# A change to a kernel

A Trainium2 kernel in raw Bass. Each change is traced through the code before it is run; then its result is given, and at the end why.

## The inputs

From the reference program:

~~~python
kernel_name = 'mk_seq_postln_d1_jaxref_r4_444ed0'
_drawn_inputs = setup_inputs
def setup_inputs(seed: int=0):
    np.random.seed(seed)
    _w = jnp.asarray
    def _L0_attn_setup():
        import jax, jax.numpy as jnp
        import numpy as np
        STAGES = 3
        CAUSAL = True
        def sine_positional_encoding(T, D, dtype=jnp.float32):
            pos = jnp.arange(T, dtype=dtype)[:, None]
            i = jnp.arange(D)[None, :]
            angle = pos / jnp.power(jnp.asarray(10000.0, dtype), (2 * (i // 2)).astype(dtype) / D)
            return jnp.where(i % 2 == 0, jnp.sin(angle), jnp.cos(angle))
        key = jax.random.key(seed)
        kX, kWp, kbp, kWf, kbf = jax.random.split(key, 5)
        B, T, D = (4, 1024, 256)
        X = jax.random.normal(kX, (B, T, D), dtype=jnp.float32)
        Wp = jax.random.normal(kWp, (D, (STAGES + 1) * D), dtype=jnp.float32) / np.sqrt(D)
        bp = jnp.zeros(((STAGES + 1) * D,), dtype=jnp.float32)
        Wf = jax.random.normal(kWf, (D, STAGES * D), dtype=jnp.float32) / np.sqrt(D)
        bf = jnp.zeros((STAGES * D,), dtype=jnp.float32)
        return {'X': X, 'Wp': Wp, 'bp': bp, 'Wf': Wf, 'bf': bf}
    _L0_attn_in = _L0_attn_setup()
    def _L0_ffn_setup():
        import jax, jax.numpy as jnp
        import numpy as np
        DIM = 256
        HIDDEN = 768
        SCALE = 1.0 / 127.0
        def _dequant(w_int, dtype):
            return w_int.astype(dtype) * jnp.asarray(SCALE, dtype)
        key = jax.random.key(seed)
        k_x, k_g, k_u, k_d = jax.random.split(key, 4)
        x = jax.random.normal(k_x, (4, 512, DIM), dtype=jnp.float32)
        w_gate = jax.random.randint(k_g, (HIDDEN, DIM), -127, 128, dtype=jnp.int32)
        w_up = jax.random.randint(k_u, (HIDDEN, DIM), -127, 128, dtype=jnp.int32)
        w_down = jax.random.randint(k_d, (DIM, HIDDEN), -127, 128, dtype=jnp.int32)
        return {'x': x, 'w_gate': w_gate, 'w_up': w_up, 'w_down': w_down}
    _L0_ffn_in = _L0_ffn_setup()
    _d = {'L0_attn_X': _L0_attn_in['X'], 'L0_attn_Wp': _L0_attn_in['Wp'], 'L0_attn_bp': _L0_attn_in['bp'], 'L0_attn_Wf': _L0_attn_in['Wf'], 'L0_attn_bf': _L0_attn_in['bf'], 'L0_ffn_w_gate': _L0_ffn_in['w_gate'], 'L0_ffn_w_up': _L0_ffn_in['w_up'], 'L0_ffn_w_down': _L0_ffn_in['w_down']}
    _x0 = _d['L0_attn_X']
    _d['L0_attn_X'] = jax.random.normal(jax.random.fold_in(jax.random.key(seed), 1), (4, 2048, 256), dtype=_x0.dtype)
    del _x0
    return _d
def setup_inputs(seed=0):
    import zlib
    import numpy as np
    out = dict(_drawn_inputs(seed))
    spreads = {'L0_attn_bp': (0.0, 0.1), 'L0_attn_bf': (0.0, 0.1)}
    factors = {}
    for name, (base, spread) in spreads.items():
        noise = np.random.default_rng([zlib.crc32(name.encode()), seed]).standard_normal(out[name].shape)
        drawn = base * np.exp(spread * noise) if base else spread * noise
        out[name] = jnp.asarray(drawn.astype(out[name].dtype))
    for name, factor in factors.items():
        out[name] = (out[name] * factor).astype(out[name].dtype)
    return out
~~~

## The kernel

This version passes the check below. Parts that the changes do not touch are left out, as marked.

~~~python
from contextlib import ExitStack
import numpy as np
import concourse.bass as bass
from concourse import mybir
F32 = mybir.dt.float32
F16 = mybir.dt.float16
I32 = mybir.dt.int32
F32R = mybir.dt.float32r
ALU = mybir.AluOpType
ACT = mybir.ActivationFunctionType
P = 128
NB, T, D = 4, 2048, 256
NS = 3
NA = T // P
NG, CG = 4, 64
W = NB * CG
KEEP = 47
NF = P // 2
NU = NS * NG
NE = NA - 1
# ... lines 21 to 26 stand in the diff
PBK = 4
KT = D // P
NL = 2 * P
HID = 768
HM = HID // P
NTOK = NB * P
# ... lines 33 to 35 left out
HS = 2.0 ** -2
QS = 1.0 / 127.0
def program(nc, XT, X, WP, BP, WF, BFC, BFR, POSR, CM, CB, EF, EI, ONES, IDENT, WGT, WUT, WDT, OUT):
    fscr_ap = nc.dram_tensor("filter_rows", [NS * D, NL * 2], F16).ap()
    gate_ap = nc.dram_tensor("gates", [NS, NA, P, NG * W], F32).ap()
    with ExitStack() as ctx:
        def sb(name, shape, dt=F32, scope=ctx):
            return scope.enter_context(nc.sbuf_tensor(name, shape, dt))
        def sem(name):
            return ctx.enter_context(nc.semaphore(name))
# ... lines 46 to 49 left out
        bank = [ctx.enter_context(nc.psum_tensor(f"bank{i}", [P, 512], F32)) for i in range(8)]
# ... lines 51 to 57 left out
        bst = sb("bst", [P, 2, NB, 6])
        mv = sb("mv", [P, 2, NB, 2])
        rs = sb("rs", [P, 2, NB])
        nb = sb("nb", [P, 2, NB])
        minus = sb("minus", [P, NB])
        mhalf = sb("mhalf", [P, NB])
        epst = sb("epst", [P, NB])
        tick = sb("tick", [P, 2])
        with ExitStack() as ffn:
            sg = sb("sg", [P, 3, NTOK], F32, ffn)
            hf = sb("hf", [P, 3, NTOK], F32, ffn)
            hh = sb("hh", [P, 2, HM, NTOK], F16, ffn)
            hl = sb("hl", [P, 2, HM, NTOK], F16, ffn)
            zz = sb("zz", [P, NB, D], F32, ffn)
            oo = sb("oo", [P, 2, NB, D], F32, ffn)
        ef = sb("ef", [P, NA, 2, P], F16)
        ei = sb("ei", [P, 2, T])
        wfx = sb("wfx", [P, NU, 2, CG])
        bfr = sb("bfr", [P, NS * D])
        prod = sb("prod", [P, 3, 2, W])
# ... lines 78 to 84 stand in the diff
            xl = sb("xl", [P, 2, KT, NTOK], F16, ffn)
            x1 = sb("x1", [P, 2, NB, D], F32, ffn)
            x1n = sb("x1n", [P, 3, NB, D], F32, ffn)
        xs = sb("xs", [P, XSS, 2, KT, P], F32R)
        bp = sb("bp", [P, (NS + 1) * D])
        posr = sb("posr", [P, 2, 2, P])
        bfc = sb("bfc", [P, NS * D // P])
# ... lines 92 to 98 stand in the diff
        yh1 = sb("yh1", [P, NA, W], F16)
        yl1 = sb("yl1", [P, NA, W], F16)
        with nc.sbuf_tensor("wps", [P, 2, KT, (NS + 1) * D], F32R) as wps:
            pass
        gate = sb("gate", [P, NA, W])
        yh, yl = (yh0, yh1), (yl0, yl1)
        junk = yl1[:, 0:NA // NSEG]
        wg = wq[:, 0].rearrange("p (k h) -> p k h", k=KT)
# ... lines 107 to 120 stand in the diff
        s_cm = sem("s_cm")
        c_done = sem("c_done")
# ... lines 123 to 125 left out
        f_hi = sem("f_hi")
        f_rows = sem("f_rows")
# ... lines 128 to 133 stand in the diff
        x_lo = sem("x_lo")
        proj_done = sem("proj_done")
        proj_used = sem("proj_used")
        g_out = [sem(f"g_out{k}") for k in range(2)]
# ... lines 138 to 140 left out
        gate_in = [sem(f"gate_in{k}") for k in range(4)]
# ... lines 142 to 151 left out
        mult_done = sem("mult_done")
        r_done = sem("r_done")
# ... lines 154 to 160 stand in the diff
        stats = sem("stats")
        mean_ready = sem("mean_ready")
        var_ready = sem("var_ready")
        neg_ready = sem("neg_ready")
        root_ready = sem("root_ready")
        rstd = sem("rstd")
# ... lines 167 to 172 left out
        u_done = sem("u_done")
        sg_ready = sem("sg_ready")
# ... lines 175 to 180 stand in the diff
        out_done = [sem(f"out_done{k}") for k in range(2)]
        xview = X.rearrange("b (a t) d -> t a b d", t=P)
        oview = OUT.rearrange("b (a t) d -> t a b d", t=P)
        w_src = [w[:, h * n:(h + 1) * n] for w, n in ((WGT, 1), (WUT, 1), (WDT, HM // 2)) for h in range(2)]
# ... lines 185 to 188 left out
        def unscale(u):
            return iscl[:, u % 3:u % 3 + 1].bitcast(F32)
        def slot(s):
# ... lines 192 to 204 left out
        def count2(k):
            return k * 2 + 3 if k + 2 < NA else NA + k
        with nc.Block() as block:
            @block.sync
            def _(sp):
                def load_x(m):
                    sp.dma_start(xt[:, m % XTS], XT[:, :, m % NA]).then_inc(xt_in[m % XTS], 16)
                def load_filter(s):
                    u, j = s // NSUB, s % NSUB
                    i, g = u // NG, u % NG
                    src = bass.AP(tensor=fscr_ap.tensor, offset=(i * D + g * CG + j * CS) * (2 * NL),
                                  ap=[[2, P], [2 * NL, CS], [1, 2 * P]])
                    sp.dma_start(toep[:, slot(s)], src).then_inc(toep_in[slot(s)], 16)
                def load_piece(q):
                    src = bass.AP(tensor=fscr_ap.tensor, offset=q * CQ * (2 * NL), ap=[[2, P], [2 * NL, CQ], [1, 2 * P]])
                    sp.dma_start(toep[:, 0, q % 2 * CQ:(q % 2 + 1) * CQ], src).then_inc(piece_in[q % 2], 16)
                def load_gate(u, q):
                    sp.dma_start(gate[:, 4 * q:4 * q + 4], gate_ap[u // NG, 4 * q:4 * q + 4, :, u % NG * W:(u % NG + 1) * W]
                                 .rearrange("a p w -> p a w")).then_inc(gate_in[q], 16)
# ... lines 224 to 233 stand in the diff
                sp.dma_start(bfc[:], BFC).then_inc(s_wf, 16)
                load_x(2)
                for m in range(2 * NA):
                    p, a = m // NA, m % NA
                    if m + XTS < 2 * NA:
                        sp.wait_ge(x_lo, NB * (m + 1))
                        load_x(m + XTS)
# ... lines 241 to 244 left out
                    if m == 8:
                        sp.wait_ge(f_stored, 16)
                        sp.wait_ge(wp_lo, 3)
                        load_piece(0)
                        load_piece(1)
                    if p == 1 and a in (3, 5, 6, 8, 9, 11):
                        q = (a - 3) // 3 * 2 + (a - 3) % 3 // 2
                        sp.wait_ge(toep_done, q + 1)
                        load_piece(q + 2)
# ... lines 254 to 279 stand in the diff
                        s = NSUB * (u + 1) + j
                        if s + TSLOT < NU * NSUB:
                            sp.wait_ge(toep_done, 2 * s + 2)
                            load_filter(s + TSLOT)
                        if u < NU - 1:
# ... lines 285 to 297 stand in the diff
                    load_rows(k + 2)
                for k in range(NA):
# ... lines 300 to 308 stand in the diff
                    p = n // NT
                    pe.wait_ge(x_lo, n + 1)
                    if n >= PBK:
                        pe.wait_ge(proj_used, n - PBK + 1)
                    for k in range(KT):
                        if n == 0:
                            pe.wait_ge(wp_lo, k + 1)
                        for q, (hx, hw) in enumerate(((0, 0), (0, 1), (1, 0))):
                            mm = pe.matmul(b_proj[n % PBK][:, :], xs[:, n % XSS, hx, k, :],
# ... lines 318 to 320 left out
                def state(u, k):
                    n = u * NE + k
                    e0 = k if turned(u // NG) else NA - 1 - k
                    if k == 0:
                        pe.wait_ge(yl_ready, NQ * (u + 1))
                    if n >= 1:
                        pe.wait_ge(mult_done, n)
                    for q, (e, v) in enumerate(((0, yh), (0, yl), (1, yh))):
                        mm = pe.matmul(b_state[:, 0:W], ef[:, e0, e, :], v[u % 2][:, k, :],
                                       start=(k == 0 and q == 0), stop=(k == NE - 1 and q == 2), skip_group_check=True)
                    mm.then_inc(st_done, 1)
                def toeplitz(u, q, part):
# ... lines 333 to 344 left out
                    for c in range(part * CQ // 2, (part + 1) * CQ // 2):
# ... lines 346 to 350 left out
                        mm = pe.matmul(dst, lag[:, 1], yh[u % 2][:, :, cols], start=False, stop=True)
                    if part == 1:
                        mm.then_inc(toep_done, 1)
                def norm(u):
                    pe.wait_ge(sq_done, NG * NSEG if u < NG else NG * NSEG + (u - NG + 1) * NSEG)
                    pe.matmul(b_norm[:, 0:NSEG], ones[:], nrm[:, u % NG, :],
# ... lines 357 to 369 stand in the diff
                    if k >= 1:
                        pe.wait_ge(xl_ready, k * KT)
                    for t in range(KT):
                        for b in range(NB):
                            mm = pe.transpose(b_t[t][:, b * P:(b + 1) * P], x1n[:, k % 3, b, t * P:(t + 1) * P], ident[:])
                        mm.then_inc(tr_done, 1)
                def ffn_up(k, m, wt, dst):
                    pe.wait_ge(xh_ready, k * KT + KT)
                    pe.wait_ge(xl_ready, k * KT + KT)
                    for t in range(KT):
                        for v in (xh, xl):
                            mm = pe.matmul(dst[:, :], wt[:, t, m * P:(m + 1) * P], v[:, k % 2, t, :],
# ... lines 382 to 391 left out
                def down(k):
                    pe.wait_ge(hh_ready, k * HM + HM)
                    pe.wait_ge(hl_ready, k * HM + HM)
                    pe.wait_ge(zz_ready, k * 2 + 1)
                    for b in range(NB):
                        for m in range(HM):
                            for h in (hh, hl):
                                mm = pe.matmul(b_d[b // 2][:, (b % 2) * D:(b % 2 + 1) * D],
                                               h[:, k % 2, m, b * P:(b + 1) * P], wd[:, m, :],
# ... lines 401 to 406 stand in the diff
                        pe.wait_ge(s_wf, 48)
                        for m in range(6):
                            for h in range(2):
                                mm = pe.matmul(bank[m // 3][:, m % 3 * P:(m % 3 + 1) * P], wf[:, h, m * P:(m + 1) * P],
                                               posr[:, turned(m // 2), h, :], start=(h == 0), stop=(h == 1))
                            mm.then_inc(f_done, 1)
                    if 14 <= n < 14 + NS:
# ... lines 414 to 416 left out
                        for r in range(2):
                            for h in range(2):
                                mm = pe.matmul(c_bank[i][:, r * D:(r + 1) * D], cm[:, h, r, :], wf[:, h, i * D:(i + 1) * D],
# ... lines 420 to 425 left out
                for n in range(NT):
# ... lines 427 to 432 left out
                    if n % 6 == 4 and 1 <= n // 6 <= NQ:
                        toeplitz(0, n // 6 - 1, 0)
# ... lines 435 to 442 stand in the diff
                            if k % 2:
                                toeplitz(u + 1, k // 2, 0)
                            elif k:
                                toeplitz(u + 1, k // 2 - 1, 1)
# ... lines 447 to 462 stand in the diff
                            pe.wait_ge(mult_done, NU * NE)
                            up_part(0, 1)
                        if k == 0 and u >= 1:
                            readout(u - 1, NA - 1)
                for k in range(NA):
                    for m in range(HM):
# ... lines 469 to 471 left out
                        if m == 1:
                            if k + 1 < NA:
# ... lines 474 to 488 stand in the diff
                    nc.scalar.activation(xs[:, n % XSS, 0], src, ACT.Copy).then_inc(x_hi, 1)
                def weights(ks, cols):
                    nc.scalar.activation(wps[:, 0, ks, cols], wp[:, ks, cols], ACT.Copy).then_inc(wp_hi, 1)
                def first_squares(s):
                    act.wait_ge(proj_used, NB * (2 * s + 2))
                    for g in range(NG):
                        if NG * s + g:
                            act.wait_ge(sq_done, NG * s + g)
                        nc.scalar.activation(junk, y[:, g, 2 * s:2 * s + 2, :], ACT.Square,
                                             accum_out=nrm[:, g, s:s + 1]).then_inc(sq_done, 1)
                def high(u, q):
# ... lines 500 to 508 left out
                    nc.scalar.activation(yh[u % 2][:, :, cols], y[:, u % NG, :, cols], ACT.Copy,
                                         scale=scale(u)).then_inc(yh_ready, 1)
                def evacuate(u, q):
                    m = u * NQ + q
                    act.wait_ge(toep_done, m + 1)
                    nc.scalar.activation(
                        y[:, u % NG, :, q * QW:(q + 1) * QW].rearrange("p a (c b) -> p c a b", b=NB),
# ... lines 516 to 527 stand in the diff
                    for t in range(KT):
                        nc.scalar.activation(xh[:, k % 2, t, :], b_t[t][:, :], ACT.Copy, scale=XS).then_inc(xh_ready, 1)
                def silu(k, m):
                    act.wait_ge(g_done, k * HM + m + 1)
                    if m >= 3 or k >= 1:
                        act.wait_ge(hf_ready, k * HM + m - 2)
                    nc.scalar.activation(sg[:, m % 3, :], b_g[m % 2][:, :], ACT.Silu, scale=QS / XS).then_inc(sg_ready, 1)
# ... lines 535 to 537 left out
                def normalise(dst, src, slot, b, done):
                    nc.scalar.activation(dst[:, b, :], src[:, b, :], ACT.Identity, bias=nb[:, slot, b:b + 1],
                                         scale=rs[:, slot, b:b + 1]).then_inc(done, 1)
                def norm1(k, parts):
                    act.wait_ge(rstd, k + 1 if k < 2 else count1(k - 2))
                    for b in parts:
                        normalise(x1n[:, k % 3], x1[:, k % 2], 0, b, x1n_ready)
                def norm2(k):
                    if k >= 2:
                        act.wait_ge(out_done[k % 2], k // 2 * 16)
# ... lines 548 to 564 stand in the diff
                        act.dma_start(cb[:], CB).then_inc(s_cm, 16)
                        act.dma_start(cm[:], CM).then_inc(s_cm, 16)
                    if n == 8:
                        act.wait_ge(f_zero, 1)
                        for m in range(6):
                            act.wait_ge(f_tmp, m + 1)
                            nc.scalar.activation(frow[:, m, taps(m), 0], ftmp[:, m * P:(m + 1) * P],
                                                 ACT.Copy).then_inc(f_hi, 1)
# ... lines 573 to 592 left out
                for u in range(NU + 1):
                    for k in range(NA):
                        if k % 2 and k < NA - 1 and u + 1 < NU:
                            high(u + 1, (k + 1) // 2)
                        if k == NA - 1 and u + 2 < NU:
                            high(u + 2, 0)
                        if k % 2 == 0 and k >= 2 and u + 1 < NU:
# ... lines 600 to 615 stand in the diff
                for k in range(NA):
# ... lines 617 to 623 left out
                    if k + 2 < NA and k >= 1:
                        act.wait_ge(zz_ready, k * 2 + 1)
                    for m in range(3, HM):
                        silu(k, m)
                        high_h(k, m - 1)
                        if m < HM - 1 and k + 2 < NA:
                            norm1(k + 2, range(2 * m - 6, 2 * m - 4))
# ... lines 631 to 637 stand in the diff
                    dve.wait_ge(wp_hi, count)
                    nc.vector.tensor_tensor(wps[:, 1, ks, cols], wp[:, ks, cols], wps[:, 0, ks, cols].bitcast(F32),
                                            ALU.subtract).then_inc(wp_lo, 1)
                def collect(n):
# ... lines 642 to 644 left out
                    if b == 0 and m >= 2:
                        dve.wait_ge(g_out[s], staged(m - 2) if m - 2 < NA else NA // 2 * 16 + ((m - 2 - NA) // 2 + 1) * 32)
                    dve.wait_ge(proj_done, n + 1)
                    if p == 0:
                        nc.vector.tensor_tensor(
                            y[:, :, a, :].rearrange("p g (c b) -> p g c b", b=NB)[:, :, :, b],
# ... lines 651 to 661 stand in the diff
                    nc.vector.tensor_reduce(total[:], b_norm[:, 0:NSEG], mybir.AxisListType.X,
                                            ALU.add).then_inc(norm_sum, 1)
                    dve.wait_ge(norm_sum, u + 1)
                    nc.vector.tensor_scalar(ebits[:], total[:].bitcast(I32), 24, None,
# ... lines 666 to 681 left out
                def coefficients(i):
# ... lines 683 to 685 left out
                    for r in range(2):
                        sign = r == 1 and turned(i)
                        nc.vector.scalar_tensor_tensor(
                            out=wfx[:, i * NG:(i + 1) * NG, r, :],
                            in0=bfr[:, i * D:(i + 1) * D].rearrange("p (g c) -> p g c", c=CG),
# ... lines 691 to 704 stand in the diff
                    dve.wait_ge(ys_ready, u * NQ + q + 1)
                    nc.vector.tensor_tensor(
                        yl[u % 2][:, :, cols], b_y[:, :].rearrange("p (a w) -> p a w", w=QW),
                        yh[u % 2][:, :, cols], ALU.subtract).then_inc(yl_ready, 1)
                def row_stats(src, slot, count):
                    for b in range(NB):
                        last = nc.vector.bn_stats(bst[:, slot, b, :], src[:, b, :])
# ... lines 712 to 719 left out
                def stats1(k, count):
                    dve.wait_ge(x1_ready, k + 1)
                    row_stats(x1[:, k % 2], 0, count)
                def low_x(k):
                    for t in range(KT):
                        dve.wait_ge(xh_ready, k * KT + t + 1)
                        nc.vector.scalar_tensor_tensor(out=xl[:, k % 2, t, :], in0=b_t[t][:, :], scalar=XS,
                                                       in1=xh[:, k % 2, t, :], op0=ALU.mult,
                                                       op1=ALU.subtract).then_inc(xl_ready, 1)
                def product(k, m):
                    dve.wait_ge(u_done, k * HM + m + 1)
                    dve.wait_ge(sg_ready, k * HM + m + 1)
                    if m >= 3 or k >= 1:
# ... lines 733 to 746 stand in the diff
                nc.vector.memset(minus[:], -1.0)
                nc.vector.memset(epst[:], EPS)
                nc.vector.memset(mhalf[:], -0.5).then_inc(const_ready, 1)
                dve.sem_inc(zz_ready, 1)
                dve.sem_inc(oo_ready, 1)
# ... lines 752 to 786 left out
                for u in range(NU + 1):
                    for k in range(NA):
# ... lines 789 to 805 stand in the diff
                    product(k, 1)
                    if k + 1 < NA:
                        low_x(k + 1)
                    if k + 2 < NA:
                        stats1(k + 2, count1(k))
                    if k >= 1:
# ... lines 812 to 846 stand in the diff
                                            ALU.subtract).then_inc(hl_ready, 1)
                pool.wait_ge(const_ready, 1)
                for n in range(2 * NT):
                    m, b = n // NB, n % NB
                    src = xt[:, m % XTS][:, :, b, ::-1] if n < NT else xt[:, m % XTS][:, :, b, :]
# ... lines 852 to 870 stand in the diff
                    low_h(k, 0)
                    low_h(k, 1)
                    if k + 2 < NA:
                        pool.wait_ge(x1n_ready, k * NB + 2 * NB)
                        root(0, count1(k))
                    if k + 3 < NA:
# ... lines 877 to 889 stand in the diff
    t = np.arange(T)
# ... lines 891 to 910 left out
    ei = np.stack([np.concatenate([cos, -sin], 1).T, np.concatenate([sin, cos], 1).T], 1).astype(np.float32)
# ... lines 912 to 916 left out
    posr, cm, cb, ef, ei = tables()
# ... lines 918 to 943 left out
~~~

## The check

Each version is built for the chip and then run in the instruction-level simulator with its race detector on. The run must end, and the outputs must be finite and agree with the reference within bounds. A version can fail by a data race, a semaphore race, a deadlock, NaN or inf, wrong values, a read of memory that it has not written, or a refusal by the build. The simulator fills memory that was never written with NaN and refuses most reads of bytes that still belong to an earlier tile.

## Change 1, to the kernel above

~~~diff
--- before.py
+++ after.py
@@ -21,6 +21,8 @@
 NQ, CQ = 8, 8
 QW = CQ * NB
 NSUB, CS = 4, 16
+NPAIR = NA // 2
+NGATE = NPAIR + 1
 TSLOT = 3
 XTS = 3
 XSS = 4
@@ -78,7 +80,7 @@
         xt = sb("xt", [P, XTS, KT, NB, P])
         with ExitStack() as ffn:
             ident = sb("ident", [P, P], F32, ffn)
-            wi = sb("wi", [P, 2, HID], I32, ffn)
+            wi = sb("wi", [P, 4, HID], I32, ffn)
             xr = sb("xr", [P, 2, NB, D], F32, ffn)
             wq = sb("wq", [P, 3, 2 * HID], F16, ffn)
             xh = sb("xh", [P, 2, KT, NTOK], F16, ffn)
@@ -92,7 +94,7 @@
         cb = sb("cb", [P, 4])
         cm = sb("cm", [P, 2, 2, P])
         wf = sb("wf", [P, 2, NS * D])
-        spare = sb("spare", [P, 512])
+        st0 = sb("st0", [P, 2, NG, W])
         yh0 = sb("yh0", [P, NA, W], F16)
         yl0 = sb("yl0", [P, NA, W], F16)
         toep = sb("toep", [P, TSLOT, CS, 2 * P], F16)
@@ -107,14 +109,14 @@
         wu = wq[:, 1].rearrange("p (k h) -> p k h", k=KT)
         wd = wq[:, 2].rearrange("p (k h) -> p k h", k=HM)
         wp = toep[:, 0].rearrange("p c l -> p (c l)").bitcast(F32).rearrange("p (k e) -> p k e", k=KT)
-        st = toep[:, 1:3].rearrange("p u c l -> p (u c l)").bitcast(F32).rearrange("p (n s g w) -> p n s g w", n=2, s=2, g=NG)
+        st = (st0, toep[:, 2].rearrange("p c l -> p (c l)").bitcast(F32).rearrange("p (s g w) -> p s g w", s=2, g=NG))
         frow = yl0[:].rearrange("p a w -> p (a w)")[:, 0:NS * D // P * NL * 2].rearrange("p (m l h) -> p m l h", h=2, l=NL)
         ftmp = yh1[:].rearrange("p a w -> p (a w)").bitcast(F32)[:, 0:NS * D]
         b_state, b_out, b_y, b_norm = bank[1], bank[4:6], bank[6], bank[7]
         b_proj = bank[2:6]
         b_t, b_g, b_u, b_d = (bank[0], bank[6]), (bank[7], bank[2]), (bank[3], bank[1]), (bank[4], bank[5])
         s_wf = sem("s_wf")
-        wp_in = sem("wp_in")
+        wp_in = [sem(f"wp_in{k}") for k in range(3)]
         bp_in = sem("bp_in")
         s_tab = sem("s_tab")
         s_ones = sem("s_ones")
@@ -128,6 +130,7 @@
         f_stored = sem("f_stored")
         wfx_ready = sem("wfx_ready")
         xt_in = [sem(f"xt_in{k}") for k in range(XTS)]
+        x0_in = [sem(f"x0_in{b}") for b in range(NB)]
         wp_hi = sem("wp_hi")
         wp_lo = sem("wp_lo")
         x_hi = sem("x_hi")
@@ -154,7 +157,7 @@
         z_done = sem("z_done")
         gated = sem("gated")
         id_in = sem("id_in")
-        w_in = [sem(f"w_in{k}") for k in range(2)]
+        w_in = [sem(f"w_in{k}") for k in range(4)]
         w_cast = sem("w_cast")
         xr_in = [sem(f"xr_in{k}") for k in range(2)]
         x1_ready = sem("x1_ready")
@@ -175,6 +178,8 @@
         hf_ready = sem("hf_ready")
         hh_ready = sem("hh_ready")
         hl_ready = sem("hl_ready")
+        hl_last = sem("hl_last")
+        oo_last = sem("oo_last")
         d_done = sem("d_done")
         zz_ready = sem("zz_ready")
         oo_ready = sem("oo_ready")
@@ -224,10 +229,12 @@
                 def load_rows(k):
                     sp.dma_start(xr[:, k % 2], xview[:, k]).then_inc(xr_in[k % 2], 16)
                 def load_weights(e):
-                    sp.dma_start(wi[:, e % 2].rearrange("p (k h) -> p k h", k=w_src[e].shape[1]), w_src[e]).then_inc(
-                        w_in[e % 2], 16)
-                load_x(0)
-                sp.wait_ge(wp_in, 16)
+                    sp.dma_start(wi[:, e % 4].rearrange("p (k h) -> p k h", k=w_src[e].shape[1]), w_src[e]).then_inc(
+                        w_in[e % 4], 16)
+                for b in range(NB):
+                    sp.dma_start(xt[:, 0, :, b], XT[:, :, 0, b]).then_inc(x0_in[b], 16)
+                sp.wait_ge(wp_in[0], 16)
+                sp.wait_ge(wp_in[1], 16)
                 load_x(1)
                 sp.dma_start(wf[:], WF).then_inc(s_wf, 16)
                 sp.dma_start(posr[:], POSR).then_inc(s_wf, 16)
@@ -254,26 +261,27 @@
                     if p == 1 and a in (12, 14):
                         sp.wait_ge(toep_done, NQ - 1 + (a - 12) // 2)
                         load_piece(NQ + (a - 12) // 2)
+                    if p == 1 and a == 13:
+                        load_filter(NSUB + 1)
                     sp.wait_ge(proj_used, NB * (m + 1))
                     if p == 0:
-                        sp.dma_start(gate_ap[1, a], st[:, m % 2, 0].rearrange("p g w -> p (g w)")).then_inc(g_out[m % 2], 16)
+                        sp.dma_start(gate_ap[1, a], st[m % 2][:, 0].rearrange("p g w -> p (g w)")).then_inc(g_out[m % 2], 16)
                     else:
                         for s in range(2):
-                            sp.dma_start(gate_ap[2 * s, a], st[:, m % 2, s].rearrange("p g w -> p (g w)")).then_inc(g_out[m % 2], 16)
-                sp.wait_ge(g_out[0], NA // 2 * 48)
+                            sp.dma_start(gate_ap[2 * s, a], st[m % 2][:, s].rearrange("p g w -> p (g w)")).then_inc(g_out[m % 2], 16)
                 sp.wait_ge(g_out[1], NA // 2 * 16 + 7 * 32)
                 load_gate(0, 0)
-                load_filter(NSUB + 1)
                 load_gate(0, 1)
-                load_gate(0, 2)
                 sp.wait_ge(g_out[1], NA // 2 * 48)
                 load_filter(NSUB + 2)
+                sp.wait_ge(g_out[0], NA // 2 * 48)
+                load_gate(0, 2)
                 load_gate(0, 3)
                 for u in range(NU):
                     if u == NU - 2:
                         load_rows(0)
-                        load_weights(0)
-                        load_weights(1)
+                        for e in range(4):
+                            load_weights(e)
                         load_rows(1)
                         sp.dma_start(ident[:], IDENT).then_inc(id_in, 16)
                     for j in range(4):
@@ -285,13 +293,18 @@
                             if u < NU - NG:
                                 sp.wait_ge(sq_done, NG * NSEG + u * NSEG + 2 * j + 2)
                             else:
-                                sp.wait_ge(gated, u * NA + 4 * j + 4)
+                                sp.wait_ge(gated, u * NGATE + 2 * j + 3)
                             load_gate(u + 1, j)
                 def store(k):
                     sp.wait_ge(oo_ready, k * NB + NB + 1)
                     sp.dma_start(oview[:, k], oo[:, k % 2]).then_inc(out_done[k % 2], 16)
-                for e in range(2, 6):
-                    sp.wait_ge(w_cast, e - 1)
+                def store_half(k, h):
+                    sp.wait_ge(oo_ready, k * NB + h + 3)
+                    if h:
+                        sp.wait_ge(oo_last, 1)
+                    sp.dma_start(oview[:, k, 2 * h:2 * h + 2], oo[:, k % 2, 2 * h:2 * h + 2]).then_inc(out_done[k % 2], 16)
+                for e in range(4, 6):
+                    sp.wait_ge(w_cast, e - 3)
                     load_weights(e)
                 for k in range(3):
                     sp.wait_ge(x1_ready, k + 1)
@@ -300,9 +313,12 @@
                     if k + 5 < NA:
                         sp.wait_ge(x1_ready, k + 4)
                         load_rows(k + 5)
-                    store(k)
+                    if k < NA - 1:
+                        store(k)
+                store_half(NA - 1, 0)
+                store_half(NA - 1, 1)
                 sp.wait_ge(out_done[0], NA // 2 * 16)
-                sp.wait_ge(out_done[1], NA // 2 * 16)
+                sp.wait_ge(out_done[1], NA // 2 * 16 + 16)
             @block.tensor
             def _(pe):
                 def project(n):
@@ -357,13 +373,15 @@
                               start=True, stop=True).then_inc(norm_done, 1)
                 def readout(u, a):
                     n = u * NE + a - 1
+                    m = u * NPAIR + (a - 1) // 2
                     e0 = NA - 1 - a if turned(u // NG) else a
-                    if n >= 2:
-                        pe.wait_ge(z_done, n - 1)
+                    half = (a - 1) % 2
+                    if half == 0 and m >= 2:
+                        pe.wait_ge(z_done, m - 1)
                     pe.wait_ge(mult_done, n + 1)
                     for h in range(2):
-                        mm = pe.matmul(b_out[n % 2][:, 0:W], ei[:, h, e0 * P:(e0 + 1) * P], prod[:, n % 3, h, :],
-                                       start=(h == 0), stop=(h == 1))
+                        mm = pe.matmul(b_out[m % 2][:, half * W:(half + 1) * W], ei[:, h, e0 * P:(e0 + 1) * P],
+                                       prod[:, n % 3, h, :], start=(h == 0), stop=(h == 1))
                     mm.then_inc(r_done, 1)
                 def transposes(k):
                     pe.wait_ge(x1n_ready, k * NB + NB)
@@ -401,6 +419,22 @@
                                                start=(m == 0 and h is hh), stop=(m == HM - 1 and h is hl))
                         if b % 2:
                             mm.then_inc(d_done, 1)
+                def down_last(k):
+                    pe.wait_ge(zz_ready, k * 2 + 1)
+                    for m in range(HM):
+                        pe.wait_ge(hh_ready, k * HM + m + 1)
+                        if m < HM - 1:
+                            pe.wait_ge(hl_ready, k * HM + m + 1)
+                        else:
+                            pe.wait_ge(hl_last, 1)
+                        for b in range(NB):
+                            for h in (hh, hl):
+                                mm = pe.matmul(b_d[b // 2][:, (b % 2) * D:(b % 2 + 1) * D],
+                                               h[:, k % 2, m, b * P:(b + 1) * P], wd[:, m, :],
+                                               start=(m == 0 and h is hh and b % 2 == 0),
+                                               stop=(m == HM - 1 and h is hl), skip_group_check=True)
+                            if m == HM - 1 and b % 2:
+                                mm.then_inc(d_done, 1)
                 for n in range(NT):
                     project(n)
                     if n == 5:
@@ -435,8 +469,6 @@
                         toeplitz(0, n // 6 - 1, 1)
                 for u in range(NU + 1):
                     for k in range(NA):
-                        if u < NU and k < NE:
-                            state(u, k)
                         if k == 0 and 1 <= u < NU:
                             toeplitz(u, NQ - 1, 1)
                         if u + 1 < NU:
@@ -447,16 +479,18 @@
                         if k == 1 and u + 2 < NU:
                             pe.wait_ge(norm_sum, u + 2)
                             norm(u + 2)
-                        if k == 11 and u == NU - 1:
+                        if k == 10 and u == NU - 1:
                             pe.wait_ge(id_in, 16)
                             pe.wait_ge(toep_out, NU * NQ)
                             transposes(0)
+                        if u < NU and k < NE:
+                            state(u, k)
+                        if k >= 2 and u < NU:
+                            readout(u, k - 1)
                         if k == 14 and u == NU - 1:
                             pe.wait_ge(w_cast, 6)
                             pe.wait_ge(norm_sum, NU)
                             gate_part(0, 0)
-                        if k >= 2 and u < NU:
-                            readout(u, k - 1)
                         if k == NA - 1 and u == NU - 1:
                             up_part(0, 0)
                             gate_part(0, 1)
@@ -474,15 +508,17 @@
                                 transposes(k + 1)
                             if k >= 1:
                                 if k == 1:
-                                    pe.wait_ge(z_done, NU * NE)
+                                    pe.wait_ge(z_done, NU * NPAIR)
                                 down(k - 1)
-                down(NA - 1)
+                down_last(NA - 1)
             @block.scalar
             def _(act):
                 def split(n):
                     m, b = n // NB, n % NB
-                    if b == 0:
-                        act.wait_ge(xt_in[m % XTS], (m // XTS + 1) * 16)
+                    if m == 0:
+                        act.wait_ge(x0_in[b], 16)
+                    elif b == 0:
+                        act.wait_ge(xt_in[m % XTS], (m // XTS + (m % XTS > 0)) * 16)
                     if n >= XSS:
                         act.wait_ge(proj_done, n - XSS + 1)
                     src = xt[:, m % XTS][:, :, b, ::-1] if n < NT else xt[:, m % XTS][:, :, b, :]
@@ -516,12 +552,12 @@
                         b_toep(u, q)[:, :].rearrange("p (c a b) -> p c a b", c=CQ, b=NB), ACT.Copy,
                         scale=unscale(u)).then_inc(toep_out, 1)
                 def square(u, s):
-                    act.wait_ge(gated, u * NA + 2 * s + 2)
+                    act.wait_ge(gated, u * NGATE + s + 2)
                     nc.scalar.activation(gate[:, 2 * s:2 * s + 2], y[:, u % NG, 2 * s:2 * s + 2], ACT.Square,
                                          accum_out=nrm[:, u % NG, s:s + 1]).then_inc(sq_done, 1)
                 def cast(e):
-                    act.wait_ge(w_in[e % 2], (e // 2 + 1) * 16)
-                    nc.scalar.activation(wq[:, e // 2, e % 2 * HID:(e % 2 + 1) * HID], wi[:, e % 2], ACT.Copy).then_inc(
+                    act.wait_ge(w_in[e % 4], (e // 4 + 1) * 16)
+                    nc.scalar.activation(wq[:, e // 2, e % 2 * HID:(e % 2 + 1) * HID], wi[:, e % 4], ACT.Copy).then_inc(
                         w_cast, 1)
                 def split_x(k):
                     act.wait_ge(tr_done, k * KT + KT)
@@ -548,17 +584,19 @@
                     act.wait_ge(rstd, count2(k + 1))
                     for b in range(NB):
                         normalise(oo[:, k % 2], zz, 1, b, oo_ready)
-                act.dma_start(wp[:, :, 0:512], WP[:, :, 0:512]).then_inc(wp_in, 16)
+                act.dma_start(wp[:, 0, 0:512], WP[:, 0, 0:512]).then_inc(wp_in[0], 16)
+                act.dma_start(wp[:, 1, 0:512], WP[:, 1, 0:512]).then_inc(wp_in[1], 16)
                 act.dma_start(bp[:], BP.partition_broadcast(P)).then_inc(bp_in, 16)
                 for n in range(NT):
                     split(n)
                     if n == 0:
-                        act.wait_ge(wp_in, 16)
+                        act.wait_ge(wp_in[0], 16)
                         weights(slice(0, 1), slice(0, 512))
+                        act.wait_ge(wp_in[1], 16)
                         weights(slice(1, 2), slice(0, 512))
-                        act.dma_start(wp[:, :, 512:1024], WP[:, :, 512:1024]).then_inc(wp_in, 16)
+                        act.dma_start(wp[:, :, 512:1024], WP[:, :, 512:1024]).then_inc(wp_in[2], 16)
                     if n == 6:
-                        act.wait_ge(wp_in, 32)
+                        act.wait_ge(wp_in[2], 16)
                         weights(slice(0, 2), slice(512, 1024))
                         act.dma_start(ones[:], ONES).then_inc(s_ones, 16)
                         act.dma_start(bfr[:], BFR.partition_broadcast(P)).then_inc(s_cm, 16)
@@ -600,16 +638,16 @@
                             evacuate(u + 1, k // 2 - 1)
                         if k == 0 and 1 <= u < NU:
                             evacuate(u, NQ - 1)
-                        if k % 2 == 0 and k >= 6 and u < NU - NG:
-                            square(u, k // 2 - 3)
-                        if k in (0, 2, 4) and 0 <= u - 1 < NU - NG:
-                            square(u - 1, 5 + k // 2)
+                        if k % 2 == 0 and k >= 8 and u < NU - NG:
+                            square(u, k // 2 - 4)
+                        if k in (0, 2, 4, 6) and 0 <= u - 1 < NU - NG:
+                            square(u - 1, 4 + k // 2)
                         if u == NU - 1:
                             if 1 <= k <= 6:
                                 cast(k - 1)
-                            if k == 9:
+                            if k == 8:
                                 norm1(0, range(NB))
-                            if k == 11:
+                            if k == 10:
                                 split_x(0)
                             if k == 13:
                                 norm1(1, range(NB))
@@ -631,7 +669,12 @@
                     high_h(k, HM - 1)
                     if k >= 1:
                         norm2(k - 1)
-                norm2(NA - 1)
+                act.wait_ge(out_done[1], (NA // 2 - 1) * 16)
+                for h in range(2):
+                    act.wait_ge(rstd, 2 * NA + h)
+                    normalise(oo[:, 1], zz, 1, 2 * h, oo_ready)
+                    if h == 0:
+                        normalise(oo[:, 1], zz, 1, 1, oo_ready)
             @block.vector
             def _(dve):
                 def weights(ks, cols, count):
@@ -651,11 +694,11 @@
                             src[:, 0:D].rearrange("p (g c) -> p g c", g=NG),
                             bp[:, 0:D].rearrange("p (g c) -> p g c", g=NG), ALU.add)
                         nc.vector.tensor_tensor(
-                            st[:, s, 0].rearrange("p g (c b) -> p (g c) b", b=NB)[:, :, b],
+                            st[s][:, 0].rearrange("p g (c b) -> p (g c) b", b=NB)[:, :, b],
                             src[:, D:2 * D], bp[:, D:2 * D], ALU.add).then_inc(proj_used, 1)
                     else:
                         nc.vector.tensor_tensor(
-                            st[:, s].rearrange("p s g (c b) -> p (s g c) b", b=NB)[:, :, b],
+                            st[s].rearrange("p s g (c b) -> p (s g c) b", b=NB)[:, :, b],
                             src[:, :], bp[:, 2 * D:4 * D], ALU.add).then_inc(proj_used, 1)
                 def factors(u):
                     dve.wait_ge(norm_done, u + 1)
@@ -691,14 +734,16 @@
                             scalar=cb[:, 2 * turned(i) + r:2 * turned(i) + r + 1],
                             in1=c_bank[i][:, r * D:(r + 1) * D].rearrange("p (g c) -> p g c", c=CG),
                             op0=ALU.mult, op1=ALU.subtract if sign else ALU.add).then_inc(wfx_ready, 1)
-                def gather(u, a):
-                    n = u * NE + a - 1
-                    if a == 1:
+                def gather(u, j):
+                    m = u * NPAIR + j
+                    a, count = 1 + 2 * j, 2 if j < NPAIR - 1 else 1
+                    if j == 0:
                         dve.wait_ge(toep_out, NQ * (u + 1))
-                    dve.wait_ge(r_done, n + 1)
+                    dve.wait_ge(r_done, u * NE + a - 1 + count)
                     nc.vector.scalar_tensor_tensor(
-                        out=y[:, u % NG, a, :], in0=b_out[n % 2][:, 0:W], scalar=unscale(u),
-                        in1=y[:, u % NG, a, :], op0=ALU.mult, op1=ALU.add).then_inc(z_done, 1)
+                        out=y[:, u % NG, a:a + count, :],
+                        in0=b_out[m % 2][:, 0:count * W].rearrange("p (a w) -> p a w", w=W), scalar=unscale(u),
+                        in1=y[:, u % NG, a:a + count, :], op0=ALU.mult, op1=ALU.add).then_inc(z_done, 1)
                 def low(u, q):
                     dve.wait_ge(yh_ready, u * NQ + q + 1)
                     cols = slice(q * QW, (q + 1) * QW)
@@ -733,14 +778,16 @@
                         dve.wait_ge(hl_ready, k * HM + m - 2)
                     nc.vector.scalar_tensor_tensor(out=hf[:, m % 3, :], in0=b_u[m % 2][:, :], scalar=HS * QS / XS,
                                                    in1=sg[:, m % 3, :], op0=ALU.mult, op1=ALU.mult).then_inc(hf_ready, 1)
+                def sum2_half(k, h):
+                    dve.wait_ge(d_done, k * 2 + h + 1)
+                    nc.vector.scalar_tensor_tensor(
+                        out=zz[:, 2 * h:2 * h + 2, :], in0=b_d[h][:, :].rearrange("p (b c) -> p b c", b=2),
+                        scalar=QS / HS, in1=x1n[:, k % 3, 2 * h:2 * h + 2, :], op0=ALU.mult,
+                        op1=ALU.add).then_inc(zz_ready, 1)
                 def sum2(k):
                     dve.wait_ge(oo_ready, k * NB + 1)
                     for h in range(2):
-                        dve.wait_ge(d_done, k * 2 + h + 1)
-                        nc.vector.scalar_tensor_tensor(
-                            out=zz[:, 2 * h:2 * h + 2, :], in0=b_d[h][:, :].rearrange("p (b c) -> p b c", b=2),
-                            scalar=QS / HS, in1=x1n[:, k % 3, 2 * h:2 * h + 2, :], op0=ALU.mult,
-                            op1=ALU.add).then_inc(zz_ready, 1)
+                        sum2_half(k, h)
                 def stats2(k, count):
                     dve.wait_ge(zz_ready, k * 2 + 2 + 1)
                     row_stats(zz, 1, count)
@@ -789,17 +836,17 @@
                         if k == 2 and u + 2 < NU:
                             factors(u + 2)
                         if k <= 1 and u >= 1:
-                            gather(u - 1, NA - 2 + k)
-                        if k >= 3 and u < NU:
-                            gather(u, k - 2)
+                            gather(u - 1, NPAIR - 2 + k)
+                        if k >= 5 and k % 2 and u < NU:
+                            gather(u, (k - 5) // 2)
                         if u < NU and k < NE:
                             multiply(u, k)
                         if k % 2 == 0 and u + 1 < NU:
                             low(u + 1, k // 2)
                         if u == NU - 1:
-                            if k in (6, 9):
-                                stats1((k - 6) // 3, (k - 6) // 3 + 1)
-                            if k == 13:
+                            if k in (5, 10):
+                                stats1(k // 5 - 1, k // 5)
+                            if k == 12:
                                 low_x(0)
                 for k in range(NA):
                     product(k, 0)
@@ -812,35 +859,57 @@
                         sum2(k - 1)
                     product(k, 2)
                     product(k, 3)
-                    if k >= 1:
+                    if 1 <= k < NA - 1:
                         stats2(k - 1, count2(k))
                     product(k, 4)
                     product(k, 5)
-                sum2(NA - 1)
-                stats2(NA - 1, 2 * NA)
+                k = NA - 1
+                dve.wait_ge(hh_ready, k * HM + HM)
+                nc.vector.tensor_tensor(hl[:, k % 2, HM - 1, :], hf[:, (HM - 1) % 3, :], hh[:, k % 2, HM - 1, :],
+                                        ALU.subtract).then_inc(hl_last, 1)
+                stats2(k - 1, count2(k))
+                dve.wait_ge(oo_ready, k * NB + 1)
+                for h in range(2):
+                    sum2_half(k, h)
+                    dve.wait_ge(zz_ready, k * 2 + h + 2)
+                    for b in (2 * h, 2 * h + 1):
+                        last = nc.vector.bn_stats(bst[:, 1, b, :], zz[:, b, :])
+                    last.then_inc(stats, 1)
+                    dve.wait_ge(stats, 2 * NA + h)
+                    if h == 0:
+                        dve.wait_ge(rstd, 2 * NA - 1)
+                    nc.vector.memset(tick[:, 0:1], 0.0)
+                    for b in (2 * h, 2 * h + 1):
+                        last = nc.vector.bn_aggr(mv[:, 1, b, :], bst[:, 1, b, :])
+                    last.then_inc(mean_ready, 1)
+                dve.wait_ge(rstd, 2 * NA + 1)
+                dve.wait_ge(out_done[1], (NA // 2 - 1) * 16)
+                nc.vector.tensor_scalar(oo[:, 1, NB - 1, :], zz[:, NB - 1, :], rs[:, 1, NB - 1:NB], nb[:, 1, NB - 1:NB],
+                                        ALU.mult, ALU.add).then_inc(oo_last, 1)
             @block.gpsimd
             def _(pool):
-                def apply(u, a):
-                    if a == 0:
+                def apply(u, j):
+                    a, count = (0, 1) if j == 0 else (2 * j - 1, 2 if j < NPAIR else 1)
+                    if j == 0:
                         pool.wait_ge(toep_out, NQ * (u + 1))
                     else:
-                        pool.wait_ge(z_done, u * NE + a)
-                    if a % 4 == 0:
-                        pool.wait_ge(gate_in[a // 4], (u + 1) * 16)
-                    nc.gpsimd.tensor_tensor(y[:, u % NG, a, :], y[:, u % NG, a, :], gate[:, a, :],
-                                            ALU.mult).then_inc(gated, 1)
+                        pool.wait_ge(z_done, u * NPAIR + j)
+                    if j % 2 == 0 and j < NPAIR:
+                        pool.wait_ge(gate_in[j // 2], (u + 1) * 16)
+                    nc.gpsimd.tensor_tensor(y[:, u % NG, a:a + count, :], y[:, u % NG, a:a + count, :],
+                                            gate[:, a:a + count, :], ALU.mult).then_inc(gated, 1)
                 def add(k):
                     pool.wait_ge(xr_in[k % 2], (k // 2 + 1) * 16)
                     add_x(nc.gpsimd, k)
-                def root(slot, count):
+                def root(slot, count, rows=slice(0, NB)):
                     pool.wait_ge(mean_ready, count)
-                    nc.gpsimd.tensor_tensor(rs[:, slot], mv[:, slot, :, 1], epst[:], ALU.add).then_inc(var_ready, 1)
-                    nc.gpsimd.tensor_tensor(nb[:, slot], mv[:, slot, :, 0], minus[:], ALU.mult).then_inc(neg_ready, 1)
+                    nc.gpsimd.tensor_tensor(rs[:, slot, rows], mv[:, slot, rows, 1], epst[:, rows], ALU.add).then_inc(var_ready, 1)
+                    nc.gpsimd.tensor_tensor(nb[:, slot, rows], mv[:, slot, rows, 0], minus[:, rows], ALU.mult).then_inc(neg_ready, 1)
                     pool.wait_ge(var_ready, count)
-                    nc.gpsimd.tensor_tensor(rs[:, slot], rs[:, slot], mhalf[:], ALU.pow).then_inc(root_ready, 1)
+                    nc.gpsimd.tensor_tensor(rs[:, slot, rows], rs[:, slot, rows], mhalf[:, rows], ALU.pow).then_inc(root_ready, 1)
                     pool.wait_ge(root_ready, count)
                     pool.wait_ge(neg_ready, count)
-                    nc.gpsimd.tensor_tensor(nb[:, slot], nb[:, slot], rs[:, slot], ALU.mult).then_inc(rstd, 1)
+                    nc.gpsimd.tensor_tensor(nb[:, slot, rows], nb[:, slot, rows], rs[:, slot, rows], ALU.mult).then_inc(rstd, 1)
                 def low_h(k, m):
                     pool.wait_ge(hh_ready, k * HM + m + 1)
                     nc.gpsimd.tensor_tensor(hl[:, k % 2, m, :], hf[:, m % 3, :], hh[:, k % 2, m, :],
@@ -852,19 +921,21 @@
                     pool.wait_ge(x_hi, n + 1)
                     nc.gpsimd.tensor_tensor(xs[:, n % XSS, 1], src, xs[:, n % XSS, 0].bitcast(F32),
                                             ALU.subtract).then_inc(x_lo, 1)
-                first_applied = ([], [], [], [0], [1], [2], [3, 4], [5], [6], [7, 8]) + tuple([k - 1] for k in range(10, NA))
                 for u in range(NU + 1):
                     for k in range(NA):
-                        if k == 0 and u >= 1:
-                            apply(u - 1, NA - 1)
-                        for a in first_applied[k] if u == 0 else [k - 1]:
-                            if u < NU and a >= 0:
-                                apply(u, a)
-                        if u == NU - 1 and k in (4, 7):
-                            pool.wait_ge(gated, u * NA + (k - 4) // 3 + 1)
-                            add((k - 4) // 3)
-                        if u == NU - 1 and k in (8, 11):
-                            root(0, (k - 8) // 3 + 1)
+                        if k <= 1 and u >= 1:
+                            apply(u - 1, NPAIR - 1 + k)
+                        if k == 2 and u < NU:
+                            apply(u, 0)
+                        if k >= 5 and k % 2 and u < NU:
+                            apply(u, (k - 3) // 2)
+                        if u == NU - 1 and k in (2, 7):
+                            t = k // 5
+                            pool.wait_ge(gated, u * NGATE + (t + 1) // 2 + 1)
+                            add(t)
+                        if u == NU - 1 and k in (6, 11):
+                            root(0, k // 5)
+                pool.wait_ge(gated, NU * NGATE)
                 pool.wait_ge(x1n_ready, NB)
                 add(2)
                 for k in range(NA):
@@ -877,13 +948,17 @@
                         add(k + 3)
                     low_h(k, 2)
                     low_h(k, 3)
-                    if k >= 1:
+                    if 1 <= k < NA - 1:
                         pool.wait_ge(oo_ready, (k - 1) * NB + 1)
                         root(1, count2(k))
                     low_h(k, 4)
-                    low_h(k, 5)
+                    if k < NA - 1:
+                        low_h(k, 5)
+                pool.wait_ge(oo_ready, (NA - 2) * NB + 1)
+                root(1, count2(NA - 1))
                 pool.wait_ge(oo_ready, (NA - 1) * NB + 1)
-                root(1, 2 * NA)
+                root(1, 2 * NA, slice(0, 2))
+                root(1, 2 * NA + 1, slice(2, 4))
 def tables():
     k = np.arange(P)
     period = np.power(np.float32(10000.0), (2 * k).astype(np.float32) / np.float32(D)).astype(np.float32)
~~~

### Trace

1. Hunks in order.
 - Constants NPAIR=8, NGATE=9.
 - `wi` 2→4 slots (ffn scope); `spare` (2048 B) becomes `st0` (8192 B); `st` becomes (st0, toep slot 2).
 - `wp_in` becomes three semaphores; `x0_in`, four `w_in`, `hl_last`, `oo_last` appear.
 - SP: split first x load, earlier `load_filter(NSUB+1)`, reordered g_out waits, gated counts, half stores.
 - PE: `readout` pairs two rows per bank of banks 4/5, `state` moves later, `down_last`.
 - ACT: new waits in `split`, `square`, `cast`; split last norm2.
 - DVE: paired `gather`, `sum2_half`, new tail. Pool: paired `apply`, `root` with rows, new schedule.

2. Layout of the second overlaid region, in bytes from the end of `xt`, 32 B rounding. Attention side: xs 0–8192, bp –12288, posr –14336, bfc/cb –14400, cm –16448, wf –22592, st0 –30784, yh0 –38976, yl0 –47168, toep –71744. Ffn side: ident –512, wi –12800, xr –20992, wq –30208, xh –34304, xl –38400, x1 –46592, x1n –58880. Both sides grew by 6144, so xh, xl, x1 and x1n keep their places against yh0, yl0 and toep.

3. Does the larger `wi` hit live `bp` or `posr`? SP loads it at u=10, after `sp.wait_ge(proj_used, NB * (m + 1))` for m=31 and later toep_done waits. All bp and posr readers are earlier. wq covers st0, but the casts wait `w_in`, whose DMAs SP issues after g_out[0] reaches 384. Closed.

4. Space: y 65536, first region plus xt 39936+12288=52224, second 71744+16384+16384=104512. Sum 222272 plus small tensors (ones 512, bst 192 and so on). The version before sums to 216128 on the same count, already above 208 KiB, so that reserve cannot be what the build enforces for this kernel. The Trainium skill (SBUF) gives 224 KiB = 229376 active; about 7100 B remain for the smalls, some of whose declarations are omitted. It probably fits; a residual risk stays.

5. Startup. `x0_in[b]` covers m=0. For m=3 the wait is xt_in[0]≥16, the first load on that semaphore; m=1 waits 16, m=4 waits 32, m=6 waits 32 on xt_in[0]. All match. Each `wp_in` carries one DMA.

6. Is slot 1 free at p=1, a=13? `st` no longer touches toep slot 1, and wp is exactly 8192 B in slot 0. The old order (NSUB+1 after g_out[0] was full, g_out[1] not) fixes slot(5)=1; slot(6)=2 still waits g_out[1]=384. Free.

7. `load_gate(0, 0)` reads rows 0–3, yet g_out[0] is not awaited first. Rows 0 and 2 go through g_out[0]. DVE's collect of m=30 waits g_out[0]≥128+((28-16)//2+1)*32=352, before proj_used that SP awaits. Rows up to 12 on that parity have landed; rows 0–7 are safe. Gates 2 and 3 follow the full 384. Gate overlays wps, whose last PE reader also precedes proj_used. Closed.

8. Readout. For u=0: a=1 gives m=0, half 0; a=2 half 1; a=3 m=1; a=15 m=7, half 0. Half 1's `start` clears the bank's bits, not data (Trainium skill, PSUM), and half 0's group has already stopped. Half 0 of m≥2 waits z_done m-1, so gather m-2 has read the bank. Gather j waits r_done u*15+a-1+count: j=0 → 2, j=6 → 14, j=7 → 15. PE writes the other bank while DVE reads. Right.

9. Can this cycle? Gather j=0..5 at k=5..15, j=6,7 at k=0,1 of the next unit. Readout of row 2+2j is at PE k=3+2j, before DVE's k=5+2j. Readout of row 1+2j at PE k=2+2j needs gather j-2 at DVE k=2j+1. At the unit edge, readout(u+1,1) needs gather 6 of u, at DVE k=0. The moved `state(u,k)` follows toeplitz(u+1,k//2,0), whose low was made at DVE k-1. No cycle. The waits of `multiply` are omitted; its three prod slots are read one PE iteration before reuse.

10. Apply: j=0 row 0, j=1..7 rows 2j-1,2j, j=8 row 15. z_done u*8+j means gather j-1 is complete. Gate waits at j=0,2,4,6 precede rows 0, 3/4, 7/8, 11/12. Square s needs rows 2s,2s+1, hence apply s+1, count s+2; s=7 needs 9. Gate refill for j=3 waits u*9+9. Square(u,7) at ACT u+1,k=6 waits apply 8 at Pool u+1,k=1. SP then loads gate 3, needed at Pool k=15, and filter 3, needed at PE k=13. Fine.

11. Unit 11. Pool add(0) at k=2 writes x1 over the tail of yh0 and yl0. apply(11,0) waited toep_out 96, which follows toeplitz(11,7,1) on PE, after state(10,14); the skill says matmuls complete in order. Chain: stats1(0) DVE 5, root Pool 6, norm1(0) ACT 8, transposes PE 10, split_x ACT 10, low_x DVE 12, gate_part PE 14, after state(11,14). The second row: add 7, stats 10, root 11, norm1(1) 13. Casts 4,5 wait loads that need w_cast 1,2. No cycle.

12. Do sg or hf hit ef or ei early? g_done for m=0 follows state(11,14). hf slot 1 overlays ei, but product(0,1) follows gather(11,7), which waited every readout. Closed.

13. `down_last`: m outer, b inner. b even starts and clears the whole bank; b odd at m=0 finds clear bits and overwrites. Later products add. d_done becomes 31 after b=1 and 32 after b=3. hl_ready reaches 95 by low_h(15,4), and m=5 uses hl_last. DVE's hl write is after hh_ready 96 and its own d_done 30, so down(13) has finished reading that slot.

14. Tail counts. stats2(14) is 31; the halves make 32 and 33. zz_ready waits 32, 33 match 1+30+1, +2. DVE's oo_ready 61 is norm2(14), which waits rstd 31 from Pool's root after its loop; DVE issued stats2(14) before waiting. Pool root 32 touches rows 0:2, root 33 rows 2:4, while ACT reads 0:2. mv reuse is behind rstd 31. oo_ready reaches 63 after b=0,1 and 64 after b=2; b=3 has oo_last. Stores end out_done[1] at 112+32=144, the final wait.

15. Can half store 0 meet DVE's wait of out_done[1]≥112? It is issued after ACT, already past that same wait, raised oo_ready to 63. The seven earlier stores are already counted. No ambiguity.

16. Forecast: no fault follows from the printed lines. The riskiest new access is `load_gate(0, 0)` before the g_out[0] wait, closed by collect's own g_out wait carried through proj_used. Remaining doubt is SBUF space and omitted waits.

Verdict before the run: it passes the check (chance of passing: 85 in 100).

### Result

The version passed the check. It also gave the right result on a Trainium2 chip.

## Why change 1 passed

A near version failed with a semaphore race:

~~~text
SemaphoreRace: DVE (I-12013) increments semaphore 184:oo_ready from 64 to 65 and is not ordered after SP (I-472)'s wait for it >= 63, which can be met by Activation (I-9574) (incremented it to 62), Activation (I-9575) (incremented it to 63) and also by Activation (I-9574) (incremented it to 62) and this update: on hardware the wait may pass after either.
~~~

From that version to this one:

~~~diff
--- before.py
+++ after.py
@@ -180,4 +180,5 @@
         hl_ready = sem("hl_ready")
         hl_last = sem("hl_last")
+        oo_last = sem("oo_last")
         d_done = sem("d_done")
         zz_ready = sem("zz_ready")
@@ -299,5 +300,7 @@
                     sp.dma_start(oview[:, k], oo[:, k % 2]).then_inc(out_done[k % 2], 16)
                 def store_half(k, h):
-                    sp.wait_ge(oo_ready, k * NB + 2 * h + 3)
+                    sp.wait_ge(oo_ready, k * NB + h + 3)
+                    if h:
+                        sp.wait_ge(oo_last, 1)
                     sp.dma_start(oview[:, k, 2 * h:2 * h + 2], oo[:, k % 2, 2 * h:2 * h + 2]).then_inc(out_done[k % 2], 16)
                 for e in range(4, 6):
@@ -883,5 +886,5 @@
                 dve.wait_ge(out_done[1], (NA // 2 - 1) * 16)
                 nc.vector.tensor_scalar(oo[:, 1, NB - 1, :], zz[:, NB - 1, :], rs[:, 1, NB - 1:NB], nb[:, 1, NB - 1:NB],
-                                        ALU.mult, ALU.add).then_inc(oo_ready, 1)
+                                        ALU.mult, ALU.add).then_inc(oo_last, 1)
             @block.gpsimd
             def _(pool):
~~~

Each `store_half` must start only after its own rows of `oo` are written. At the tail `oo_ready` stands at 1+15*4=61. ACT's normalises raise it to 62 and 63 for rows 0 and 1, then to 64 for row 2. The first half waits for 63.

DVE writes row 3 after `dve.wait_ge(rstd, 2 * NA + 1)` and its `out_done[1]` wait. Neither orders it behind ACT's row 1.

In the near version that DVE instruction also incremented `oo_ready`, and the second half waited for 65. The message states the rule: the wait for 63 could be met by ACT's 62 and 63, or by ACT's 62 and DVE's update. In the second case the store could read row 1 before ACT wrote it.

Here DVE ends with `.then_inc(oo_last, 1)`, so the tail values 62 to 64 of `oo_ready` come from ACT alone, in its strict FIFO order. The second half waits for 64 and, through `if h:`, for `sp.wait_ge(oo_last, 1)`. Both of its rows are covered by separate, unambiguous waits.

The trace in hindsight. Step 14 decided the tail: "oo_ready reaches 63 after b=0,1 and 64 after b=2; b=3 has oo_last". That recounts correctly, though it did not say why a shared semaphore would fail there. Step 16 named the early `load_gate(0, 0)` as the riskiest access; step 7's chain for it recounts to 352 and holds.

The result settles the doubt of step 4 about space: the build accepted it. Step 9 on `multiply`, and step 10 on the filter's use at PE k=13, leaned on lines left out; the pass supports both without showing them. The chip run gave the right result.

To carry over. When the last rows of a buffer are split over two engines, check whether the second engine's increment can stand in for the first's in any partial wait on a shared semaphore; if it is ordered neither after that wait nor after the increments that the wait counts, giving each engine its own semaphore and having the reader wait on both removes the race.
